# A change to a kernel

A Trainium2 kernel in raw Bass. Each change is traced through the code before it is run; then its result is given, and at the end why.

## The inputs

From the reference program:

~~~python
kernel_name = 'mk_conv_seq_d2_conv_nchw512_6b88d6'
~~~

The reference program's inputs, by name, type and shape:

~~~text
x: float32 [8, 512, 32, 32]
L0_conv_gn_weight: float32 [512]
L0_conv_gn_bias: float32 [512]
L0_conv_qkv_w: float32 [1536, 512]
L0_conv_qkv_b: float32 [1536]
L0_conv_out_w: float32 [512, 512]
L0_conv_out_b: float32 [512]
L1_conv_w_qkv: float32 [1536, 512, 1, 1]
L1_conv_w_dw: float32 [1536, 1, 5, 5]
L1_conv_w_pw: float32 [1536, 8, 1, 1]
L1_conv_w_proj: float32 [512, 1024, 1, 1]
~~~

## The kernel

This version passes the check below. Parts that the changes do not touch are left out, as marked.

~~~python
from contextlib import ExitStack
import numpy as np
import concourse.bass as bass
from concourse import mybir
P = 128
F32 = mybir.dt.float32
F32R = mybir.dt.float32r
ALU = mybir.AluOpType
ACT = mybir.ActivationFunctionType
AX_X = mybir.AxisListType.X
NB, C, H, W = 8, 512, 32, 32
L = H * W
CB = C // P
NHEAD, CH = 8, 64
PAIRS = NHEAD // 2
QB = L // P
GN_EPS = 1e-5
TAPS = 5
PAD = TAPS // 2
HP = H + 2 * PAD
DIM = 8
HEADS_SET = P // DIM
SETS = C // P
BLOCKS = 3 * SETS
ATT_EPS = 1e-15
HALF = 512
UNITS = NHEAD * QB
NW = P + HEADS_SET
FILL0 = 6
TAP_STEPS = TAPS * TAPS
CONV_STEPS = TAP_STEPS + 1
CHAIN = [1 if i < 3 else (0 if i % 2 else 1) for i in range(TAP_STEPS)]
CHUNK = [6, 5, 5, 5, 5]
def layer1_chunks():
    chunks = []
    for m in range(BLOCKS + 1):
        for r in range(len(CHUNK)):
            groups = []
            j, t = divmod(m, 3)
            if r == 0 and m > 0:
                groups += [("PW", m - 1, h) for h in range(2)]
            if r == 1 and m + 1 < BLOCKS:
                groups += [("P1", m + 1, h) for h in range(2)]
            if m < BLOCKS and t == 1:
                if r == 0:
                    groups += [("TK", j, h) for h in range(2)]
                if r == 2:
                    groups += [("TV", j, h) for h in range(2)]
                if r == 3:
                    groups += [("VK", 0, j)]
                if r == 4:
                    groups += [("NUM", 0, j, g) for g in range(3)]
            if m < BLOCKS and t == 2 and r == 1:
                groups += [("TB", 0, j, h) for h in range(2)]
            if t == 0 and m > 0:
                if r == 2:
                    groups += [("VK", 1, j - 1)]
                if r == 3:
                    groups += [("NUM", 1, j - 1, g) for g in range(3)]
                if r == 4:
                    groups += [("TB", 1, j - 1, h) for h in range(2)]
            lo = sum(CHUNK[:r])
            steps = [("CONV", m, i) for i in range(lo, lo + CHUNK[r])] if m < BLOCKS else []
            if groups or steps:
                chunks.append((groups, steps))
    return chunks
def timeline(l0, l1):
    chunks = layer1_chunks() if l1 else []
    total = len(chunks)
    done = [0]
    out = []
    def take(upto):
        part = ([], [])
        while done[0] < min(upto, total):
            g, s = chunks[done[0]]
            part[0].extend(g)
            part[1].extend(s)
            done[0] += 1
        return part
    if l1:
        out += [("P1", 0, 0), ("P1", 0, 1)]
    if l0:
        out += [("STATS",), ("MEAN",), ("VAR",)]
        first = [("V", i) for i in range(QB)] + [("QK", 0, t, h) for t in range(2) for h in range(2)]
        for i, step in enumerate(first):
            out.append(step)
            g, s = take((i + 1) * FILL0 // len(first))
            out += g + s
        out += [("S", 0), ("MAX", 0), ("EXP", 0)]
        for n in range(UNITS):
            g, s = take(FILL0 + -(-(n + 1) * (total - FILL0) // (UNITS - 1)))
            k = (len(s) + 1) // 2
            last_of_pair = n % (2 * QB) == 2 * QB - 1
            nxt = n + 1 < UNITS
            if nxt and last_of_pair:
                out += [("QK", (n + 1) // (2 * QB), t, h) for t in range(2) for h in range(2)]
            if n % 4 == 3:
                out.append(("RECIP", n // 4))
            if nxt:
                out += [("S", n + 1), ("MAX", n + 1)]
            out += s[:k] + g
            if nxt:
                out.append(("EXP", n + 1))
            if n % 4 == 0 and n > 0:
                out.append(("AV", n // 4 - 1))
            out.append(("T", n))
            out += s[k:]
        out.append(("AV", UNITS // 4 - 1))
    else:
        g, s = take(0)
    while done[0] < total:
        g, s = take(done[0] + 1)
        out += g + s
    if l1:
        out += [("PROJ", i) for i in range(2 * CB)]
    if l0:
        out += [("OUT", i) for i in range(2 * CB)]
    return out
GROUPS = ("P1", "MEAN", "VAR", "V", "QK", "PW", "TK", "TV", "VK", "NUM", "TB", "AV", "PROJ", "OUT")
def build(nc, x, w0qk, w0v, w0out, w1, wproj, pw, dw, gnw, gnb, qk_bias, v_bias, out_bias,
          identity, block_mask, head_mask, ones, out):
    STEPS = {f: timeline(*f) for f in ((True, False), (True, True), (False, True))}
    INDEX = {}
    for f, steps in STEPS.items():
        INDEX[f] = {s: i for i, s in enumerate([s for s in steps if s[0] in GROUPS])}
    G0, G1 = len(INDEX[True, False]), len(INDEX[False, True])
    assert len(INDEX[True, True]) == G0 + G1 and G0 % 2 == 0 and G1 % 2 == 0
    FIRST, BOTH, LAST = (True, False), (True, True), (False, True)
    ctx = ExitStack()
    with ctx:
        def sb(name, shape, dt=F32):
            return ctx.enter_context(nc.sbuf_tensor(name, shape, dt))
        def psum(name, shape):
            return ctx.enter_context(nc.psum_tensor(name, shape, F32))
        def sem(name):
            return ctx.enter_context(nc.semaphore(name))
        class Signal:
            def __init__(self, name, l0, l1, by=1):
                self.sem, self.l0, self.l1, self.by = sem(name), l0, l1, by
            def value(self, it, n):
                if isinstance(it, int):
                    k = self.l0 * min(it, NB) + self.l1 * max(it - 1, 0)
                    return (k + n) * self.by
                return it * ((self.l0 + self.l1) * self.by) + (n - self.l1) * self.by
        def positive(v):
            return not (isinstance(v, int) and v <= 0)
        w_small = sb("w_small", [P, CB, C])
# ... lines 148 to 166 left out
        probs = [sb(f"probs{i}", [P, L]) for i in range(2)]
        pt = sb("pt", [P, 2, QB, 2 * P])
        x1 = sb("x1", [P, CB, L])
# ... lines 170 to 190 left out
        gn_a = sb("gn_a", [P, CB])
        gn_nb = sb("gn_nb", [P, CB])
        wproj_sb = pt[:, :, :, :].rearrange("p a b c -> p (a b c)").rearrange("p (b n) -> p b n", b=2 * SETS)
        x_res = [probs[0][:, i * HALF:(i + 1) * HALF] for i in range(2)]
        y_out = [probs[1][:, i * HALF:(i + 1) * HALF] for i in range(2)]
        scores = [psum(f"scores{i}", [P, L]) for i in range(2)]
        pt_ps = psum("pt_ps", [P, QB, P])
        bank = [psum(f"bank{i}", [P, HALF]) for i in range(2)]
        const_in = sem("const_in")
        w0out_pre = sem("w0out_pre")
        setup_dve = sem("setup_dve")
        setup_pe = sem("setup_pe")
        x_in = Signal("x_in", 1, 0, 16)
        w0v_in = Signal("w0v_in", 1, 0, 16)
        w0qk_in = Signal("w0qk_in", PAIRS, 0, 16)
        w0out_in = Signal("w0out_in", 1, 0, 16)
        w1_in = Signal("w1_in", 0, SETS, 16)
        wproj_in = Signal("wproj_in", 0, 1, 16)
        x_res_in = [Signal(f"x_res_in{i}", CB, 0, 16) for i in range(2)]
        out_sent = [Signal(f"out_sent{i}", 0, CB, 16) for i in range(2)]
        product = Signal("product", G0, G1)
        emptied = [Signal(f"emptied{i}", G0 // 2, G1 // 2) for i in range(2)]
        scores_full = Signal("scores_full", UNITS, 0)
        max_done = Signal("max_done", UNITS, 0)
        bias_done = Signal("bias_done", UNITS, 0)
        exp_done = Signal("exp_done", UNITS, 0)
        pt_full = Signal("pt_full", UNITS, 0)
# ... lines 218 to 221 left out
        high_done = Signal("high_done", 4 * PAIRS, 0)
# ... lines 223 to 230 left out
        def products(f, it, step):
            return product.value(it, INDEX[f][step] + 1)
        def copies(f, it, *steps):
            last = {}
            for g in sorted(INDEX[f][s] for s in steps):
                last[g % 2] = g
            return [(b, emptied[b].value(it, g // 2 + 1)) for b, g in last.items()]
        block = ctx.enter_context(nc.Block())
        @block.sync
        def _(sp):
            for dst, src in ((pw_dense, pw), (dw_sb, dw), (gnw_sb, gnw), (gnb_sb, gnb), (qkb_sb, qk_bias),
                             (vb_sb, v_bias), (outb_sb, out_bias), (ident, identity), (bdmask, block_mask),
                             (hmask, head_mask), (mean_w, ones)):
                sp.dma_start(dst[:], src).then_inc(const_in, 16)
            def load_x(it):
                src = x[bass.ds(it, 1)] if not isinstance(it, int) else x[it:it + 1]
                sp.dma_start(u[:], src.rearrange("a (k p) t -> p (a k) t", p=P)).then_inc(x_in.sem, 16)
            def load_w0qk(j):
                sp.dma_start(w0qk_sb[:], w0qk[j]).then_inc(w0qk_in.sem, 16)
            def load_w1(j):
                sp.dma_start(w1_sb[:], w1[j]).then_inc(w1_in.sem, 16)
            load_x(0)
            sp.dma_start(w_small[:], w0v).then_inc(w0v_in.sem, 16)
            load_w0qk(0)
            load_w1(0)
            sp.dma_start(wproj_sb[:, 0:CB, :], w0out).then_inc(w0out_pre, 16)
            def iteration(it, f, more):
                l0, l1 = f
                if l0:
                    sp.wait_ge(product.sem, products(f, it, ("V", QB - 1)))
                    sp.dma_start(w_small[:], w0out).then_inc(w0out_in.sem, 16)
                for j in range(PAIRS):
                    if l0 and (j + 1 < PAIRS or more):
                        sp.wait_ge(product.sem, products(f, it, ("QK", j, 1, 1)))
                        load_w0qk((j + 1) % PAIRS)
                        if j + 1 == PAIRS:
                            load_x(it + 1)
                    if l1 and (j + 1 < SETS or l0):
                        sp.wait_ge(product.sem, products(f, it, ("P1", 3 * j + 2, 1)))
                        load_w1((j + 1) % SETS)
                if l1:
                    if l0:
                        sp.wait_ge(product.sem, products(f, it, ("AV", UNITS // 4 - 1)))
                    sp.dma_start(wproj_sb[:], wproj).then_inc(wproj_in.sem, 16)
                if l0:
                    for i in range(2 * CB):
                        if i < 2:
                            sp.wait_ge(pt_full.sem, pt_full.value(it, UNITS))
                        else:
                            for which, count in copies(f, it, ("OUT", i - 2)):
                                sp.wait_ge(emptied[which].sem, count)
                        ob, h = divmod(i, 2)
                        src = x[bass.ds(it, 1)] if not isinstance(it, int) else x[it:it + 1]
                        src = src[:, ob * P:(ob + 1) * P, h * HALF:(h + 1) * HALF]
                        sp.dma_start(x_res[i % 2], src.rearrange("a p t -> (a p) t"))\
                            .then_inc(x_res_in[i % 2].sem, 16)
                    if more:
                        sp.wait_ge(product.sem, products(f, it, ("OUT", 2 * CB - 1)))
                        sp.dma_start(w_small[:], w0v).then_inc(w0v_in.sem, 16)
            iteration(0, FIRST, True)
            with sp.Fori(1, NB - 1) as it:
                iteration(it, BOTH, True)
            iteration(NB - 1, BOTH, False)
            iteration(NB, LAST, False)
        @block.tensor
        def _(pe):
            mm = nc.tensor.matmul
            pe.wait_ge(const_in, 16 * 11)
            pe.wait_ge(w0out_pre, 16)
            for ob in range(CB):
                for j in range(PAIRS):
# ... lines 302 to 305 left out
            def group(it, f, step):
# ... lines 307 to 312 left out
                    pe.wait_ge(stats_done.sem, stats_done.value(it, 1 if kind == "MEAN" else 2))
                    rhs = mv[:, 0:1] if kind == "MEAN" else gn[:, 1:2]
                    last = mm(b[:, 0:1], mean_w[:], rhs, start=True, stop=True)
                elif kind == "V":
                    tb = step[1]
                    if tb == 0:
                        pe.wait_ge(u_ready.sem, u_ready.value(it, 1))
                        pe.wait_ge(w0v_in.sem, w0v_in.value(it, 1))
                    for k in range(CB):
                        last = mm(b[:], u[:, k, tb * P:(tb + 1) * P], w_small[:, k, :],
                                  start=(k == 0), stop=(k == CB - 1))
                elif kind == "QK":
                    _, j, t, h = step
                    if t == 0 and h == 0:
                        pe.wait_ge(w0qk_in.sem, w0qk_in.value(it, j + 1))
                    for k in range(CB):
                        last = mm(b[:], w0qk_sb[:, k, t, :], u[:, k, h * HALF:(h + 1) * HALF],
# ... lines 330 to 403 left out
                elif kind == "TB":
                    _, s, j, h = step
                    for which, count in copies(f, it, *[("NUM", s, j, g3) for g3 in ((0, 1) if h == 0 else (2,))]):
                        pe.wait_ge(emptied[which].sem, count)
                    for i in range(4):
                        last = nc.tensor.transpose(b[:, i * P:(i + 1) * P], num_t[:, 4 * h + i, :], ident[:])
                elif kind == "PROJ":
                    ob, h = divmod(step[1], 2)
                    if step[1] == 0:
                        pe.wait_ge(wproj_in.sem, wproj_in.value(it, 1))
                        for which, count in copies(f, it, *[("TB", s, j, hh) for s in range(2) for j in range(SETS) for hh in range(2)]):
                            pe.wait_ge(emptied[which].sem, count)
                    for k in range(2 * SETS):
                        last = mm(b[:], wproj_sb[:, k, ob * P:(ob + 1) * P], feat[:, k, h * HALF:(h + 1) * HALF],
                                  start=(k == 0), stop=(k == 2 * SETS - 1))
                last.then_inc(product.sem, 1)
            def iteration(it, f):
                for step in STEPS[f]:
                    if step[0] in GROUPS:
                        group(it, f, step)
                    elif step[0] == "S":
                        n = step[1]
                        j, qb, hd = n // (2 * QB), n // 2 % QB, n % 2
                        if positive(exp_done.value(it, n - 1)):
                            pe.wait_ge(exp_done.sem, exp_done.value(it, n - 1))
                        if n % (2 * QB) == 0:
                            for which, count in copies(f, it, *[("QK", j, t, h) for t in range(2) for h in range(2)]):
                                pe.wait_ge(emptied[which].sem, count)
                            pe.wait_ge(twice_done.sem, twice_done.value(it, 2 * j + 2))
                        for h in range(2):
                            for part in range(2):
                                last = mm(scores[hd][:, h * HALF:(h + 1) * HALF], q_st[:, hd, qb * P:(qb + 1) * P],
                                          k_st[:, hd, part, h * HALF:(h + 1) * HALF],
                                          start=(part == 0), stop=(part == 1))
                        last.then_inc(scores_full.sem, 1)
                    elif step[0] == "T":
                        n = step[1]
                        pe.wait_ge(exp_done.sem, exp_done.value(it, n + 1))
                        if positive(pt_copied.value(it, n)):
                            pe.wait_ge(pt_copied.sem, pt_copied.value(it, n))
                        for kb in range(QB):
                            last = nc.tensor.transpose(pt_ps[:, kb, :], probs[n % 2][:, kb * P:(kb + 1) * P], ident[:])
                        last.then_inc(pt_full.sem, 1)
            iteration(0, FIRST)
            with pe.Fori(1, NB) as it:
                iteration(it, BOTH)
            iteration(NB, LAST)
        @block.scalar
        def _(act):
            act.wait_ge(const_in, 16 * 11)
            def fn(dst, src, func, **kw):
                return nc.scalar.activation(dst, src, func, **kw)
            def iteration(it, f):
                for step in STEPS[f]:
                    kind = step[0]
                    g = INDEX[f].get(step)
                    if kind == "EXP":
                        n = step[1]
                        act.wait_ge(max_done.sem, max_done.value(it, n + 1))
                        fn(exp_bias[:, n % 4:n % 4 + 1], neg_max[:, n % 4:n % 4 + 1], ACT.Copy, scale=CH ** -0.5)\
                            .then_inc(bias_done.sem, 1)
                        act.wait_ge(bias_done.sem, bias_done.value(it, n + 1))
                        if n >= 2:
                            act.wait_ge(pt_full.sem, pt_full.value(it, n - 1))
                        fn(probs[n % 2][:], scores[n % 2][:], ACT.Exp, bias=exp_bias[:, n % 4:n % 4 + 1],
                           scale=CH ** -0.5, accum_out=row_sum[:, n % 16:n % 16 + 1]).then_inc(exp_done.sem, 1)
                    elif kind == "T":
                        n = step[1]
                        act.wait_ge(pt_full.sem, pt_full.value(it, n + 1))
                        fn(pt[:, n % 2, :, n // 2 % 2 * P:(n // 2 % 2 + 1) * P], pt_ps[:], ACT.Copy)\
                            .then_inc(pt_copied.sem, 1)
                    elif kind == "AV":
                        c = step[1]
                        act.wait_ge(inv_done.sem, inv_done.value(it, c + 1))
                        fn(inv_wide[:], inv_sum[:, c % 2, :].unsqueeze(2).broadcast_to((P, 4, CH)), ACT.Copy)\
                            .then_inc(wide_done.sem, 1)
                        act.wait_ge(product.sem, products(f, it, step))
                        if c > 0:
                            for which, count in copies(f, it, ("AV", c - 1)):
                                act.wait_ge(emptied[which].sem, count)
                        fn(inv_q[:], bank[g % 2][:, 2 * P:4 * P], ACT.Copy).then_inc(inv_q_done.sem, 1)
                    elif kind == "V":
                        act.wait_ge(product.sem, products(f, it, step))
                        tb = step[1]
                        fn(vy[:, 1:PAIRS + 1, tb * P:(tb + 1) * P],
# ... lines 489 to 534 left out
                        else:
                            last = fn(feat[:, SETS * step[1] + step[2], cols], src, ACT.Copy)
                        last.then_inc(emptied[g % 2].sem, 1)
                    elif kind == "PROJ":
                        i = step[1]
                        ob, h = divmod(i, 2)
                        for which, count in copies(f, it, step):
                            act.wait_ge(emptied[which].sem, count)
                        dst = out[bass.ds(it - 1, 1)] if not isinstance(it, int) else out[it - 1:it]
                        dst = dst[:, ob * P:(ob + 1) * P, h * HALF:(h + 1) * HALF]
                        act.dma_start(dst.rearrange("a p t -> (a p) t"), y_out[i % 2]).then_inc(out_sent[i % 2].sem, 16)
                        if i == 2 * CB - 1:
                            for s in out_sent:
                                act.wait_ge(s.sem, s.value(it, CB))
            iteration(0, FIRST)
            with act.Fori(1, NB) as it:
                iteration(it, BOTH)
            iteration(NB, LAST)
        @block.gpsimd
        def _(pool):
            pool.wait_ge(setup_dve, 1)
            with pool.Fori(0, NB) as it:
                pool.wait_ge(var_done.sem, it + 1)
                nc.gpsimd.tensor_tensor(gn[:, 3:4], gn[:, 4:5], gn[:, 5:6], ALU.pow).then_inc(std_done.sem, 1)
        @block.vector
        def _(dve):
# ... lines 561 to 574 left out
            def iteration(it, f):
                links = [0]
                def link(ins):
                    links[0] += 1
                    ins.then_inc(link_done.sem, 1)
                    dve.wait_ge(link_done.sem, link_done.value(it, links[0]))
                for step in STEPS[f]:
                    kind = step[0]
                    g = INDEX[f].get(step)
                    if kind == "MAX":
                        n = step[1]
                        dve.wait_ge(scores_full.sem, scores_full.value(it, n + 1))
                        v.tensor_reduce(neg_max[:, n % 4:n % 4 + 1], scores[n % 2][:], AX_X, ALU.max, negate=True)\
                            .then_inc(max_done.sem, 1)
# ... lines 589 to 613 left out
                                dve.wait_ge(product.sem, products(f, it, ("PW", m - 2, 1)))
# ... lines 615 to 629 left out
                    elif kind == "VAR":
# ... lines 631 to 638 left out
                        for k in range(CB):
# ... lines 640 to 642 left out
                            else:
                                link(v.tensor_scalar(u[:, k, :], u[:, k, :], gn_a[:, k:k + 1], gn_nb[:, k:k + 1],
                                                     ALU.mult, ALU.subtract))
                        v.tensor_copy(gn[:, 0:1], bank[g % 2][:, 0:1]).then_inc(emptied[g % 2].sem, 1)
                        v.tensor_copy(mv[:, 0:1], gn_a[:, 0:1]).then_inc(u_ready.sem, 1)
                    elif kind == "QK":
                        _, j, t, h = step
                        dve.wait_ge(high_done.sem, high_done.value(it, 4 * j + 2 * t + h + 1))
                        cols = slice(h * HALF, (h + 1) * HALF)
                        for hd in range(2):
                            high = (q_st[0:CH, hd, cols] if t == 0 else k_st[0:CH, hd, 0, cols]).bitcast(F32)
# ... lines 654 to 687 left out
                    elif kind == "PROJ":
                        i = step[1]
                        ob, h = divmod(i, 2)
                        dve.wait_ge(product.sem, products(f, it, step))
                        if i >= 2:
                            dve.wait_ge(out_sent[i % 2].sem, out_sent[i % 2].value(it, i // 2))
                        v.tensor_tensor(y_out[i % 2], bank[g % 2][:], x1[:, ob, h * HALF:(h + 1) * HALF], ALU.add)\
                            .then_inc(emptied[g % 2].sem, 1)
                    elif kind == "OUT":
                        i = step[1]
                        ob, h = divmod(i, 2)
                        dve.wait_ge(product.sem, products(f, it, step))
                        dve.wait_ge(x_res_in[i % 2].sem, x_res_in[i % 2].value(it, i // 2 + 1))
                        v.scalar_tensor_tensor(x1[:, ob, h * HALF:(h + 1) * HALF], bank[g % 2][:], outb2[:, ob:ob + 1],
                                               x_res[i % 2], ALU.add, ALU.add).then_inc(emptied[g % 2].sem, 1)
                assert links[0] == (LINKS0 if f[0] else 0) + (LINKS1 if f[1] else 0), links
            iteration(0, FIRST)
            with dve.Fori(1, NB) as it:
                iteration(it, BOTH)
            iteration(NB, LAST)
def kernel(x, L0_conv_gn_weight, L0_conv_gn_bias, L0_conv_qkv_w, L0_conv_qkv_b, L0_conv_out_w, L0_conv_out_b,
           L1_conv_w_qkv, L1_conv_w_dw, L1_conv_w_pw, L1_conv_w_proj):
    import concourse.bacc as bacc
    from concourse.bass_utils import run_bass_kernel_spmd
    def lay(a):
        return np.ascontiguousarray(a)
    def per_block(a):
        return lay(np.asarray(a).reshape(-1, P).T)
    x, qkv_w, qkv_b = np.asarray(x), np.asarray(L0_conv_qkv_w), np.asarray(L0_conv_qkv_b)
    w_t = qkv_w.T.reshape(CB, P, 3, PAIRS, P)
    order = np.arange(3 * C).reshape(SETS, HEADS_SET, 3, DIM).transpose(0, 2, 1, 3).reshape(-1)
    w1 = np.asarray(L1_conv_w_qkv).reshape(3 * C, C)[order].reshape(SETS, 3, P, CB, P)
    bias = qkv_b[:2 * C].reshape(2, NHEAD, CH).transpose(2, 1, 0)
    arrays = {
        "x": lay(x.reshape(NB, C, L)),
        "w0qk": lay(w_t[:, :, 0:2].transpose(3, 1, 0, 2, 4)),
        "w0v": lay(w_t[:, :, 2].reshape(CB, P, C).transpose(1, 0, 2)),
        "w0out": lay(np.asarray(L0_conv_out_w).T.reshape(CB, P, C).transpose(1, 0, 2)),
        "w1": lay(w1.transpose(0, 4, 3, 1, 2)),
        "wproj": lay(np.asarray(L1_conv_w_proj).reshape(C, 2 * C).T.reshape(2 * SETS, P, C).transpose(1, 0, 2)),
        "pw": lay(np.asarray(L1_conv_w_pw).reshape(3 * C, DIM)[order].reshape(BLOCKS, HEADS_SET, DIM, DIM)
                  .transpose(1, 3, 0, 2).reshape(P, BLOCKS, DIM)),
        "dw": lay(np.asarray(L1_conv_w_dw).reshape(3 * C, TAPS * TAPS)[order].reshape(BLOCKS, P, -1)
                  .transpose(1, 0, 2)),
        "gnw": per_block(L0_conv_gn_weight),
        "gnb": per_block(L0_conv_gn_bias),
        "qk_bias": lay(np.concatenate([bias, bias], 0)),
        "v_bias": per_block(qkv_b[2 * C:]),
        "out_bias": per_block(L0_conv_out_b),
        "identity": np.eye(P, dtype=np.float32),
        "block_mask": np.kron(np.eye(HEADS_SET), np.ones((DIM, DIM))).astype(np.float32),
        "head_mask": np.kron(np.eye(HEADS_SET), np.ones((DIM, 1))).astype(np.float32),
        "ones": np.full((P, P), 1.0 / P, np.float32),
    }
    nc = bacc.Bacc("TRN2", target_bir_lowering=False, num_devices=1, dynamic_dma_scratch_size=1024)
    args = {n: nc.dram_tensor(f"in_{n}", a.shape, F32, kind="ExternalInput").ap() for n, a in arrays.items()}
    out = nc.dram_tensor("out_0", (NB, C, L), F32, kind="ExternalOutput").ap()
    build(nc, out=out, **args)
    r = run_bass_kernel_spmd(nc, [{f"in_{n}": a for n, a in arrays.items()}], core_ids=[0])
    return r.results[0]["out_0"].reshape(NB, C, H, W)
~~~

## The check

Each version is built for the chip and then run in the instruction-level simulator with its race detector on. The run must end, and the outputs must be finite and agree with the reference within bounds. A version can fail by a data race, a semaphore race, a deadlock, NaN or inf, wrong values, a read of memory that it has not written, or a refusal by the build. The simulator fills memory that was never written with NaN and refuses most reads of bytes that still belong to an earlier tile.

## Change 1, to the kernel above

~~~diff
--- before.py
+++ after.py
@@ -26,7 +26,7 @@
 HALF = 512
 UNITS = NHEAD * QB
 NW = P + HEADS_SET
-FILL0 = 6
+FILL_FIRST, FILL_LAST = 20, 5
 TAP_STEPS = TAPS * TAPS
 CONV_STEPS = TAP_STEPS + 1
 CHAIN = [1 if i < 3 else (0 if i % 2 else 1) for i in range(TAP_STEPS)]
@@ -34,98 +34,121 @@
 def layer1_chunks():
     chunks = []
     for m in range(BLOCKS + 1):
-        for r in range(len(CHUNK)):
-            groups = []
-            j, t = divmod(m, 3)
-            if r == 0 and m > 0:
-                groups += [("PW", m - 1, h) for h in range(2)]
-            if r == 1 and m + 1 < BLOCKS:
-                groups += [("P1", m + 1, h) for h in range(2)]
-            if m < BLOCKS and t == 1:
-                if r == 0:
-                    groups += [("TK", j, h) for h in range(2)]
-                if r == 2:
-                    groups += [("TV", j, h) for h in range(2)]
-                if r == 3:
-                    groups += [("VK", 0, j)]
-                if r == 4:
-                    groups += [("NUM", 0, j, g) for g in range(3)]
-            if m < BLOCKS and t == 2 and r == 1:
-                groups += [("TB", 0, j, h) for h in range(2)]
-            if t == 0 and m > 0:
-                if r == 2:
-                    groups += [("VK", 1, j - 1)]
-                if r == 3:
-                    groups += [("NUM", 1, j - 1, g) for g in range(3)]
-                if r == 4:
-                    groups += [("TB", 1, j - 1, h) for h in range(2)]
+        j, t = divmod(m, 3)
+        window = [[] for _ in CHUNK]
+        if t != 2 and m < BLOCKS:
+            window[1].append(("P1", m + 1, 0))
+            window[3].append(("P1", m + 1, 1))
+        if t == 1:
+            window[0] += [("PW", m - 1, 0), ("PW", m - 1, 1), ("TK", j, 0)]
+            window[1] += [("TK", j, 1)]
+            if m > 1:
+                window[2] += [("TB", 1, j - 1, h) for h in range(2)]
+            window[4] += [("TV", j, 0), ("TV", j, 1)]
+        if t == 2:
+            window[0] += [("VK", 0, j)]
+            window[1] += [("NUM", 0, j, 0), ("NUM", 0, j, 1)]
+            window[2] += [("NUM", 0, j, 2), ("PW", m - 1, 0)]
+            window[3] += [("PW", m - 1, 1)]
+            if m + 1 < BLOCKS:
+                window[2].insert(1, ("P1", m + 1, 0))
+                window[3].insert(0, ("P1", m + 1, 1))
+            window[4] += [("TB", 0, j, h) for h in range(2)]
+        if t == 0 and m > 0:
+            last = m == BLOCKS
+            window[0] += [("PW", m - 1, 0), ("PW", m - 1, 1)]
+            window[2] += [("VK", 1, j - 1)]
+            window[3] += [("NUM", 1, j - 1, 0)]
+            window[4] += [("NUM", 1, j - 1, 1), ("NUM", 1, j - 1, 2)]
+            if last:
+                window[4] += [("TB", 1, j - 1, h) for h in range(2)]
+        for r, groups in enumerate(window):
             lo = sum(CHUNK[:r])
             steps = [("CONV", m, i) for i in range(lo, lo + CHUNK[r])] if m < BLOCKS else []
             if groups or steps:
                 chunks.append((groups, steps))
     return chunks
-def timeline(l0, l1):
+GROUPS = ("P1", "MEAN", "VAR", "V", "QK", "PW", "TK", "TV", "VK", "NUM", "TB", "AV", "PROJ", "OUT")
+BY_VECTOR = ("VK", "NUM", "PROJ", "OUT")
+def timeline(l0, l1, l2):
     chunks = layer1_chunks() if l1 else []
-    total = len(chunks)
-    done = [0]
-    out = []
+    done, out = [0], []
+    def add(groups, steps):
+        steps, late = list(steps), []
+        per = -(-len(steps) // max(1, len(groups)))
+        for g in groups:
+            out.append(g)
+            part, steps = steps[:per], steps[per:]
+            out.extend(part[:1])
+            out.extend(late)
+            late = [("COPY", g)] if g[0] in BY_VECTOR else []
+            out.extend(part[1:])
+        out.extend(steps[:1] + late + steps[1:])
     def take(upto):
-        part = ([], [])
-        while done[0] < min(upto, total):
-            g, s = chunks[done[0]]
-            part[0].extend(g)
-            part[1].extend(s)
+        groups, steps = [], []
+        while done[0] < min(upto, len(chunks)):
+            groups += chunks[done[0]][0]
+            steps += chunks[done[0]][1]
             done[0] += 1
-        return part
+        return groups, steps
     if l1:
         out += [("P1", 0, 0), ("P1", 0, 1)]
     if l0:
-        out += [("STATS",), ("MEAN",), ("VAR",)]
-        first = [("V", i) for i in range(QB)] + [("QK", 0, t, h) for t in range(2) for h in range(2)]
-        for i, step in enumerate(first):
-            out.append(step)
-            g, s = take((i + 1) * FILL0 // len(first))
-            out += g + s
+        out.append(("STATS",))
+    first = [("PROJ", i) for i in range(2 * CB)] if l2 else []
+    if l0:
+        first.insert(min(1, len(first)), ("MEAN",))
+        first.insert(min(3, len(first)), ("VAR",))
+        first += [("V", i) for i in range(QB)] + [("QK", 0, t, h) for t in (1, 0) for h in range(2)]
+    for i, step in enumerate(first):
+        g, s = take((i + 1) * FILL_FIRST // len(first))
+        add([step] + g, s)
+    if l0:
         out += [("S", 0), ("MAX", 0), ("EXP", 0)]
+        rest = len(chunks) - done[0] - FILL_LAST
+        begun = done[0]
         for n in range(UNITS):
-            g, s = take(FILL0 + -(-(n + 1) * (total - FILL0) // (UNITS - 1)))
-            k = (len(s) + 1) // 2
-            last_of_pair = n % (2 * QB) == 2 * QB - 1
+            g, s = take(begun + (n + 1) * rest // UNITS if l1 else 0)
             nxt = n + 1 < UNITS
-            if nxt and last_of_pair:
-                out += [("QK", (n + 1) // (2 * QB), t, h) for t in range(2) for h in range(2)]
+            if nxt and n % (2 * QB) == 2 * QB - 1:
+                out += [("QK", (n + 1) // (2 * QB), t, h) for t in (1, 0) for h in range(2)]
+            if nxt:
+                out.append(("S", n + 1))
+            k = len(s) // 2
+            add(g[:len(g) // 2], s[:k])
+            if nxt:
+                out.append(("MAX", n + 1))
+            add(g[len(g) // 2:], s[k:-1])
             if n % 4 == 3:
-                out.append(("RECIP", n // 4))
-            if nxt:
-                out += [("S", n + 1), ("MAX", n + 1)]
-            out += s[:k] + g
+                out += [("RECIP", n // 4), ("WIDE", n // 4)]
+            if n % 4 == 0 and n > 0:
+                out.append(("AV", n // 4 - 1))
             if nxt:
                 out.append(("EXP", n + 1))
+            out += s[-1:] if k or s else []
             if n % 4 == 0 and n > 0:
-                out.append(("AV", n // 4 - 1))
+                out.append(("COPY", ("AV", n // 4 - 1)))
             out.append(("T", n))
-            out += s[k:]
-        out.append(("AV", UNITS // 4 - 1))
-    else:
-        g, s = take(0)
-    while done[0] < total:
+        out += [("AV", UNITS // 4 - 1), ("COPY", ("AV", UNITS // 4 - 1))]
+        for i in range(2 * CB):
+            g, s = take(done[0] + 1 if i % 2 else 0)
+            add([("OUT", i)] + g, s)
+    while done[0] < len(chunks):
         g, s = take(done[0] + 1)
-        out += g + s
-    if l1:
-        out += [("PROJ", i) for i in range(2 * CB)]
-    if l0:
-        out += [("OUT", i) for i in range(2 * CB)]
+        add(g, s)
     return out
-GROUPS = ("P1", "MEAN", "VAR", "V", "QK", "PW", "TK", "TV", "VK", "NUM", "TB", "AV", "PROJ", "OUT")
 def build(nc, x, w0qk, w0v, w0out, w1, wproj, pw, dw, gnw, gnb, qk_bias, v_bias, out_bias,
           identity, block_mask, head_mask, ones, out):
-    STEPS = {f: timeline(*f) for f in ((True, False), (True, True), (False, True))}
+    FLAGS = [(True, False, False), (True, True, False), (True, True, True), (False, True, True), (False, False, True)]
+    BEGIN, SECOND, STEADY, DRAIN, END = FLAGS
+    STEPS = {f: timeline(*f) for f in FLAGS}
     INDEX = {}
     for f, steps in STEPS.items():
         INDEX[f] = {s: i for i, s in enumerate([s for s in steps if s[0] in GROUPS])}
-    G0, G1 = len(INDEX[True, False]), len(INDEX[False, True])
-    assert len(INDEX[True, True]) == G0 + G1 and G0 % 2 == 0 and G1 % 2 == 0
-    FIRST, BOTH, LAST = (True, False), (True, True), (False, True)
+    G0, G2 = len(INDEX[BEGIN]), len(INDEX[END])
+    G1 = len(INDEX[SECOND]) - G0
+    assert len(INDEX[STEADY]) == G0 + G1 + G2 and G0 % 2 == 0 and G1 % 2 == 0 and G2 % 2 == 0
+    x1_dram = nc.dram_tensor("x1_dram", (NB, C, L), F32, kind="Internal").ap()
     ctx = ExitStack()
     with ctx:
         def sb(name, shape, dt=F32):
@@ -135,13 +158,13 @@
         def sem(name):
             return ctx.enter_context(nc.semaphore(name))
         class Signal:
-            def __init__(self, name, l0, l1, by=1):
-                self.sem, self.l0, self.l1, self.by = sem(name), l0, l1, by
+            def __init__(self, name, l0, l1, l2=0, by=1):
+                self.sem, self.l0, self.l1, self.l2, self.by = sem(name), l0, l1, l2, by
             def value(self, it, n):
                 if isinstance(it, int):
-                    k = self.l0 * min(it, NB) + self.l1 * max(it - 1, 0)
+                    k = self.l0 * min(it, NB) + self.l1 * min(max(it - 1, 0), NB) + self.l2 * max(it - 2, 0)
                     return (k + n) * self.by
-                return it * ((self.l0 + self.l1) * self.by) + (n - self.l1) * self.by
+                return it * ((self.l0 + self.l1 + self.l2) * self.by) + (n - self.l1 - 2 * self.l2) * self.by
         def positive(v):
             return not (isinstance(v, int) and v <= 0)
         w_small = sb("w_small", [P, CB, C])
@@ -191,7 +214,7 @@
         gn_a = sb("gn_a", [P, CB])
         gn_nb = sb("gn_nb", [P, CB])
         wproj_sb = pt[:, :, :, :].rearrange("p a b c -> p (a b c)").rearrange("p (b n) -> p b n", b=2 * SETS)
-        x_res = [probs[0][:, i * HALF:(i + 1) * HALF] for i in range(2)]
+        res = [probs[0][:, i * HALF:(i + 1) * HALF] for i in range(2)]
         y_out = [probs[1][:, i * HALF:(i + 1) * HALF] for i in range(2)]
         scores = [psum(f"scores{i}", [P, L]) for i in range(2)]
         pt_ps = psum("pt_ps", [P, QB, P])
@@ -200,16 +223,17 @@
         w0out_pre = sem("w0out_pre")
         setup_dve = sem("setup_dve")
         setup_pe = sem("setup_pe")
-        x_in = Signal("x_in", 1, 0, 16)
-        w0v_in = Signal("w0v_in", 1, 0, 16)
-        w0qk_in = Signal("w0qk_in", PAIRS, 0, 16)
-        w0out_in = Signal("w0out_in", 1, 0, 16)
-        w1_in = Signal("w1_in", 0, SETS, 16)
-        wproj_in = Signal("wproj_in", 0, 1, 16)
-        x_res_in = [Signal(f"x_res_in{i}", CB, 0, 16) for i in range(2)]
-        out_sent = [Signal(f"out_sent{i}", 0, CB, 16) for i in range(2)]
-        product = Signal("product", G0, G1)
-        emptied = [Signal(f"emptied{i}", G0 // 2, G1 // 2) for i in range(2)]
+        x_in = Signal("x_in", 1, 0, 0, 16)
+        w0v_in = Signal("w0v_in", 1, 0, 0, 16)
+        w0qk_in = Signal("w0qk_in", PAIRS, 0, 0, 16)
+        w0out_in = Signal("w0out_in", 1, 0, 0, 16)
+        w1_in = Signal("w1_in", 0, SETS, 0, 16)
+        wproj_in = Signal("wproj_in", 0, 1, 0, 16)
+        res_in = [Signal(f"res_in{i}", CB, 0, CB, 16) for i in range(2)]
+        x1_sent = Signal("x1_sent", 1, 0, 0, 16)
+        out_sent = [Signal(f"out_sent{i}", 0, 0, CB, 16) for i in range(2)]
+        product = Signal("product", G0, G1, G2)
+        emptied = [Signal(f"emptied{i}", G0 // 2, G1 // 2, G2 // 2) for i in range(2)]
         scores_full = Signal("scores_full", UNITS, 0)
         max_done = Signal("max_done", UNITS, 0)
         bias_done = Signal("bias_done", UNITS, 0)
@@ -254,44 +278,61 @@
             load_w0qk(0)
             load_w1(0)
             sp.dma_start(wproj_sb[:, 0:CB, :], w0out).then_inc(w0out_pre, 16)
+            def image(t, i):
+                return t[i:i + 1] if isinstance(i, int) else t[bass.ds(i, 1)]
+            def load_res(it, f, src, kind, i):
+                if i >= 2:
+                    for which, count in copies(f, it, (kind, i - 2)):
+                        sp.wait_ge(emptied[which].sem, count)
+                ob, h = divmod(i, 2)
+                src = src[:, ob * P:(ob + 1) * P, h * HALF:(h + 1) * HALF]
+                sp.dma_start(res[i % 2], src.rearrange("a p t -> (a p) t")).then_inc(res_in[i % 2].sem, 16)
             def iteration(it, f, more):
-                l0, l1 = f
+                l0, l1, l2 = f
+                last_image = it - 2 if isinstance(it, int) else sp.snap(it - 2)
+                if l2:
+                    if not l0:
+                        sp.wait_ge(product.sem, product.value(it, 0))
+                    sp.wait_ge(x1_sent.sem, x1_sent.value(it - 1, 0))
+                    for i in range(2 * CB):
+                        load_res(it, f, image(x1_dram, last_image), "PROJ", i)
+                loads = []
                 if l0:
-                    sp.wait_ge(product.sem, products(f, it, ("V", QB - 1)))
-                    sp.dma_start(w_small[:], w0out).then_inc(w0out_in.sem, 16)
-                for j in range(PAIRS):
-                    if l0 and (j + 1 < PAIRS or more):
-                        sp.wait_ge(product.sem, products(f, it, ("QK", j, 1, 1)))
-                        load_w0qk((j + 1) % PAIRS)
-                        if j + 1 == PAIRS:
+                    loads.append((("V", QB - 1), "w0out", 0))
+                    loads += [(("QK", j, 0, 1), "w0qk", j + 1) for j in range(PAIRS) if j + 1 < PAIRS or more]
+                if l1:
+                    loads += [(("P1", 3 * j + 2, 1), "w1", j + 1) for j in range(SETS) if j + 1 < SETS or l0]
+                for user, what, j in sorted(loads, key=lambda load: INDEX[f][load[0]]):
+                    sp.wait_ge(product.sem, products(f, it, user))
+                    if what == "w0out":
+                        sp.dma_start(w_small[:], w0out).then_inc(w0out_in.sem, 16)
+                    elif what == "w1":
+                        load_w1(j % SETS)
+                    else:
+                        load_w0qk(j % PAIRS)
+                        if j == PAIRS:
                             load_x(it + 1)
-                    if l1 and (j + 1 < SETS or l0):
-                        sp.wait_ge(product.sem, products(f, it, ("P1", 3 * j + 2, 1)))
-                        load_w1((j + 1) % SETS)
                 if l1:
                     if l0:
                         sp.wait_ge(product.sem, products(f, it, ("AV", UNITS // 4 - 1)))
+                    elif l2:
+                        sp.wait_ge(product.sem, products(f, it, ("PROJ", 2 * CB - 1)))
                     sp.dma_start(wproj_sb[:], wproj).then_inc(wproj_in.sem, 16)
                 if l0:
+                    sp.wait_ge(pt_full.sem, pt_full.value(it, UNITS))
                     for i in range(2 * CB):
-                        if i < 2:
-                            sp.wait_ge(pt_full.sem, pt_full.value(it, UNITS))
-                        else:
-                            for which, count in copies(f, it, ("OUT", i - 2)):
-                                sp.wait_ge(emptied[which].sem, count)
-                        ob, h = divmod(i, 2)
-                        src = x[bass.ds(it, 1)] if not isinstance(it, int) else x[it:it + 1]
-                        src = src[:, ob * P:(ob + 1) * P, h * HALF:(h + 1) * HALF]
-                        sp.dma_start(x_res[i % 2], src.rearrange("a p t -> (a p) t"))\
-                            .then_inc(x_res_in[i % 2].sem, 16)
+                        load_res(it, f, image(x, it), "OUT", i)
                     if more:
-                        sp.wait_ge(product.sem, products(f, it, ("OUT", 2 * CB - 1)))
+                        for which, count in copies(f, it, ("OUT", 2 * CB - 1)):
+                            sp.wait_ge(emptied[which].sem, count)
                         sp.dma_start(w_small[:], w0v).then_inc(w0v_in.sem, 16)
-            iteration(0, FIRST, True)
-            with sp.Fori(1, NB - 1) as it:
-                iteration(it, BOTH, True)
-            iteration(NB - 1, BOTH, False)
-            iteration(NB, LAST, False)
+            iteration(0, BEGIN, True)
+            iteration(1, SECOND, True)
+            with sp.Fori(2, NB - 1) as it:
+                iteration(it, STEADY, True)
+            iteration(NB - 1, STEADY, False)
+            iteration(NB, DRAIN, False)
+            iteration(NB + 1, END, False)
         @block.tensor
         def _(pe):
             mm = nc.tensor.matmul
@@ -323,7 +364,7 @@
                                   start=(k == 0), stop=(k == CB - 1))
                 elif kind == "QK":
                     _, j, t, h = step
-                    if t == 0 and h == 0:
+                    if t == 1 and h == 0:
                         pe.wait_ge(w0qk_in.sem, w0qk_in.value(it, j + 1))
                     for k in range(CB):
                         last = mm(b[:], w0qk_sb[:, k, t, :], u[:, k, h * HALF:(h + 1) * HALF],
@@ -410,9 +451,10 @@
                 elif kind == "PROJ":
                     ob, h = divmod(step[1], 2)
                     if step[1] == 0:
-                        pe.wait_ge(wproj_in.sem, wproj_in.value(it, 1))
-                        for which, count in copies(f, it, *[("TB", s, j, hh) for s in range(2) for j in range(SETS) for hh in range(2)]):
-                            pe.wait_ge(emptied[which].sem, count)
+                        pe.wait_ge(wproj_in.sem, wproj_in.value(it, 0))
+                        if not f[1]:
+                            for i in range(2):
+                                pe.wait_ge(emptied[i].sem, emptied[i].value(it, 0))
                     for k in range(2 * SETS):
                         last = mm(b[:], wproj_sb[:, k, ob * P:(ob + 1) * P], feat[:, k, h * HALF:(h + 1) * HALF],
                                   start=(k == 0), stop=(k == 2 * SETS - 1))
@@ -444,10 +486,12 @@
                         for kb in range(QB):
                             last = nc.tensor.transpose(pt_ps[:, kb, :], probs[n % 2][:, kb * P:(kb + 1) * P], ident[:])
                         last.then_inc(pt_full.sem, 1)
-            iteration(0, FIRST)
-            with pe.Fori(1, NB) as it:
-                iteration(it, BOTH)
-            iteration(NB, LAST)
+            iteration(0, BEGIN)
+            iteration(1, SECOND)
+            with pe.Fori(2, NB) as it:
+                iteration(it, STEADY)
+            iteration(NB, DRAIN)
+            iteration(NB + 1, END)
         @block.scalar
         def _(act):
             act.wait_ge(const_in, 16 * 11)
@@ -463,6 +507,9 @@
                         fn(exp_bias[:, n % 4:n % 4 + 1], neg_max[:, n % 4:n % 4 + 1], ACT.Copy, scale=CH ** -0.5)\
                             .then_inc(bias_done.sem, 1)
                         act.wait_ge(bias_done.sem, bias_done.value(it, n + 1))
+                        if n == 1 and f[2]:
+                            for sent in out_sent:
+                                act.wait_ge(sent.sem, sent.value(it, CB))
                         if n >= 2:
                             act.wait_ge(pt_full.sem, pt_full.value(it, n - 1))
                         fn(probs[n % 2][:], scores[n % 2][:], ACT.Exp, bias=exp_bias[:, n % 4:n % 4 + 1],
@@ -472,11 +519,13 @@
                         act.wait_ge(pt_full.sem, pt_full.value(it, n + 1))
                         fn(pt[:, n % 2, :, n // 2 % 2 * P:(n // 2 % 2 + 1) * P], pt_ps[:], ACT.Copy)\
                             .then_inc(pt_copied.sem, 1)
-                    elif kind == "AV":
+                    elif kind == "WIDE":
                         c = step[1]
                         act.wait_ge(inv_done.sem, inv_done.value(it, c + 1))
                         fn(inv_wide[:], inv_sum[:, c % 2, :].unsqueeze(2).broadcast_to((P, 4, CH)), ACT.Copy)\
                             .then_inc(wide_done.sem, 1)
+                    elif kind == "AV":
+                        c = step[1]
                         act.wait_ge(product.sem, products(f, it, step))
                         if c > 0:
                             for which, count in copies(f, it, ("AV", c - 1)):
@@ -535,21 +584,28 @@
                         else:
                             last = fn(feat[:, SETS * step[1] + step[2], cols], src, ACT.Copy)
                         last.then_inc(emptied[g % 2].sem, 1)
-                    elif kind == "PROJ":
-                        i = step[1]
+                    elif step[0] == "COPY" and step[1][0] == "PROJ":
+                        i = step[1][1]
                         ob, h = divmod(i, 2)
-                        for which, count in copies(f, it, step):
+                        for which, count in copies(f, it, step[1]):
                             act.wait_ge(emptied[which].sem, count)
-                        dst = out[bass.ds(it - 1, 1)] if not isinstance(it, int) else out[it - 1:it]
+                        dst = out[bass.ds(it - 2, 1)] if not isinstance(it, int) else out[it - 2:it - 1]
                         dst = dst[:, ob * P:(ob + 1) * P, h * HALF:(h + 1) * HALF]
                         act.dma_start(dst.rearrange("a p t -> (a p) t"), y_out[i % 2]).then_inc(out_sent[i % 2].sem, 16)
-                        if i == 2 * CB - 1:
-                            for s in out_sent:
-                                act.wait_ge(s.sem, s.value(it, CB))
-            iteration(0, FIRST)
-            with act.Fori(1, NB) as it:
-                iteration(it, BOTH)
-            iteration(NB, LAST)
+                    elif step == ("COPY", ("OUT", 2 * CB - 1)):
+                        for which, count in copies(f, it, ("OUT", 2 * CB - 2), ("OUT", 2 * CB - 1)):
+                            act.wait_ge(emptied[which].sem, count)
+                        dst = x1_dram[bass.ds(it, 1)] if not isinstance(it, int) else x1_dram[it:it + 1]
+                        act.dma_start(dst.rearrange("a (k p) t -> p (a k) t", p=P), x1[:]).then_inc(x1_sent.sem, 16)
+                if not f[0] and f[2]:
+                    for sent in out_sent:
+                        act.wait_ge(sent.sem, sent.value(it, CB))
+            iteration(0, BEGIN)
+            iteration(1, SECOND)
+            with act.Fori(2, NB) as it:
+                iteration(it, STEADY)
+            iteration(NB, DRAIN)
+            iteration(NB + 1, END)
         @block.gpsimd
         def _(pool):
             pool.wait_ge(setup_dve, 1)
@@ -579,6 +635,10 @@
                     ins.then_inc(link_done.sem, 1)
                     dve.wait_ge(link_done.sem, link_done.value(it, links[0]))
                 for step in STEPS[f]:
+                    if step[0] in BY_VECTOR or step[0] == "AV":
+                        continue
+                    if step[0] == "COPY":
+                        step = step[1]
                     kind = step[0]
                     g = INDEX[f].get(step)
                     if kind == "MAX":
@@ -647,7 +707,7 @@
                         v.tensor_copy(mv[:, 0:1], gn_a[:, 0:1]).then_inc(u_ready.sem, 1)
                     elif kind == "QK":
                         _, j, t, h = step
-                        dve.wait_ge(high_done.sem, high_done.value(it, 4 * j + 2 * t + h + 1))
+                        dve.wait_ge(high_done.sem, high_done.value(it, 4 * j + 2 * (1 - t) + h + 1))
                         cols = slice(h * HALF, (h + 1) * HALF)
                         for hd in range(2):
                             high = (q_st[0:CH, hd, cols] if t == 0 else k_st[0:CH, hd, 0, cols]).bitcast(F32)
@@ -691,20 +751,26 @@
                         dve.wait_ge(product.sem, products(f, it, step))
                         if i >= 2:
                             dve.wait_ge(out_sent[i % 2].sem, out_sent[i % 2].value(it, i // 2))
-                        v.tensor_tensor(y_out[i % 2], bank[g % 2][:], x1[:, ob, h * HALF:(h + 1) * HALF], ALU.add)\
+                        dve.wait_ge(res_in[i % 2].sem, res_in[i % 2].value(it, i // 2 + 1))
+                        v.tensor_tensor(y_out[i % 2], bank[g % 2][:], res[i % 2], ALU.add)\
                             .then_inc(emptied[g % 2].sem, 1)
                     elif kind == "OUT":
                         i = step[1]
                         ob, h = divmod(i, 2)
                         dve.wait_ge(product.sem, products(f, it, step))
-                        dve.wait_ge(x_res_in[i % 2].sem, x_res_in[i % 2].value(it, i // 2 + 1))
+                        before = CB if f[2] else 0
+                        dve.wait_ge(res_in[i % 2].sem, res_in[i % 2].value(it, before + i // 2 + 1))
+                        if i == 0 and f[1]:
+                            dve.wait_ge(x1_sent.sem, x1_sent.value(it, 0))
                         v.scalar_tensor_tensor(x1[:, ob, h * HALF:(h + 1) * HALF], bank[g % 2][:], outb2[:, ob:ob + 1],
-                                               x_res[i % 2], ALU.add, ALU.add).then_inc(emptied[g % 2].sem, 1)
+                                               res[i % 2], ALU.add, ALU.add).then_inc(emptied[g % 2].sem, 1)
                 assert links[0] == (LINKS0 if f[0] else 0) + (LINKS1 if f[1] else 0), links
-            iteration(0, FIRST)
-            with dve.Fori(1, NB) as it:
-                iteration(it, BOTH)
-            iteration(NB, LAST)
+            iteration(0, BEGIN)
+            iteration(1, SECOND)
+            with dve.Fori(2, NB) as it:
+                iteration(it, STEADY)
+            iteration(NB, DRAIN)
+            iteration(NB + 1, END)
 def kernel(x, L0_conv_gn_weight, L0_conv_gn_bias, L0_conv_qkv_w, L0_conv_qkv_b, L0_conv_out_w, L0_conv_out_b,
            L1_conv_w_qkv, L1_conv_w_dw, L1_conv_w_pw, L1_conv_w_proj):
     import concourse.bacc as bacc
~~~

### Trace

1. The diff in order:
   - `FILL0` becomes `FILL_FIRST, FILL_LAST = 20, 5`.
   - `layer1_chunks` places P1, PW, TK, TV, VK, NUM and TB in new windows.
   - `timeline` gains `l2`, `COPY` and `WIDE` steps, PROJ at the start of an iteration, QK with t=1 first, and OUT mixed with the last chunks.
   - `FLAGS` names five iteration kinds; `x1_dram` is new; `Signal` gains `l2`.
   - `res` (probs[0]) holds both residuals; `res_in` and `out_sent` are recounted, and `x1_sent` is new.
   - SP reloads residuals for PROJ and sorts its weight loads.
   - PE changes the w0qk wait and the PROJ waits.
   - ACT gets the out_sent wait at n=1, `WIDE`, and the stores of y_out and x1.
   - DVE handles COPY steps, high_done order and the new residual waits.
   - Parts of `group` and of the ACT and DVE iterations are left out.

2. Are the counts right? For a register `it`, `value` is it*(l0+l1+l2) + n - l1 - 2*l2. At it=2, n=0 that is 2*l0+l1, and the integer form gives 2*l0 + 1*l1 + 0. They agree. At it=9 (END) the integer form gives 8*l0 + 8*l1 + 7*l2, matching eight layer-0, eight layer-1 and seven earlier PROJ passes.

3. Is `x1_dram` read before it is written? SP waits `x1_sent.value(it - 1, 0)` and reads image it-2. At it=2: 16, so image 0 has landed. At it=8: 112, images 0 to 6, and image 6 is read. At it=9: 128, image 7. The full increments arrive first, so the data is in DRAM.

4. Can x1 be overwritten while its store is in flight? At OUT 0 the vector engine waits `x1_sent.value(it, 0)`, all stores of earlier iterations. The store itself waits the emptied counts of OUT 6 and OUT 7, on both banks. Closed.

5. Can `res` be reloaded too early? With `more`, SP waits the copy of OUT 7, and the copy of OUT 6 precedes it in the strict FIFO of VectorE. At it=8 no such wait exists, only `product.value(it, 0)`. The last products of STEADY are NUM 1, NUM 2, TB 0, TB 1; TB waits for the vector copies of NUM, which come after COPY OUT 7 on that queue. That orders the reload. The end of DRAIN has the same tail for PROJ 7.

6. Can EXP damage the residual or y_out? EXP 0 writes probs[0] after max_done, which the vector engine raises after its PROJ copies. EXP 1 writes probs[1] after both `out_sent` counts. PROJ 0's wproj wait at it=2 is 16, the load issued in iteration 1; T copies over `pt` only after later PE work. No fault in these aliases.

7. Do delayed copies deadlock? With groups g and g+1, `add` emits COPY g after g+1 and before g+2. PE group g+2 is the first that reuses the bank, so the vector engine can reach COPY g first. With no CONV steps, `per` is 0 and `late` is still flushed after each following group and at the end. AV has its own COPY after `s[-1:]`; WIDE c stands at n=4c+3 ahead of AV c. QK order (1,0) matches `2 * (1 - t)`, and the w0qk reload waits on (0,1), the last one. No cycle appears.

8. Chunk counts: m=0 to 11 give five each, 60; m=12 gives windows 0, 2, 3, 4, four more, so 64. In STEADY, 20 go in the first phase, 64-20-5=39 in the unit loop, four beside OUT 1, 3, 5, 7, and one in the final loop. The last P1 is in m=10, before OUT overwrites x1.

9. PROJ of image it-2 now runs beside layer 1 of image it-1, and both use `feat`. Does TB overwrite `feat` before PROJ has read it? The printed copy writes `feat[:, SETS*step[1] + step[2], cols]`, with no image parity. PROJ reads `feat[:, k, h*HALF:...]` for all k in 0..7. So all eight PROJ steps must precede TB(0,0,h).
   The first TB is in m=2, window 4: chunk index 14.
   STEADY: `first` has 8+2+8+4=22 entries, and PROJ 7 is entry 9. Chunks through it: 10*20//22=9, indices 0 to 8. Index 14 comes later. Clean.
   SECOND and END: one has no PROJ, the other no chunks. Clean.

10. DRAIN, (False, True, True): `first` is only the eight PROJ steps, so the fill is (i+1)*20//8: 2, 5, 7, 10, 12, 15, 17, 20. At i=5, `take(15)` returns chunks 12, 13, 14. The emitted order is PROJ 5, groups of those chunks ending in TB(0,0,0), TB(0,0,1), then PROJ 6, PROJ 7. These TB steps belong to image 7, while PROJ 6 and 7 still project image 6.

11. Is that a race or an ordered overwrite? TB(0,0,0) has group index g, TB(0,0,1) g+1, PROJ 6 g+2, PROJ 7 g+3. The bank-reuse wait sits in the omitted start of `group`, but the emptied counts are built for it: PROJ 6 takes TB 0's bank and must follow TB 0's copy, which is the write to `feat`. PROJ 7 likewise follows TB 1's copy. The TB copies follow the TB products, hence PROJ 0 to 5. So the accesses are ordered, in the wrong order: PROJ 6 and 7 read block k=0 from image 7.

12. Effect: ob=3, both halves, of output image 6 (channels 384 to 511, all 1024 positions) sum seven feature blocks of image 6 and one of image 7. All numbers are finite and initialised. No later step rewrites that output. Whether it exceeds the bound depends on the size of the projection against the residual, which is not printed; one of eight blocks in a full output block is a large part of it.

13. Weighing: the counts, DRAM round trip, aliases and delayed copies hold. The fault in DRAIN is met on every schedule and needs no race. The forecast is finite wrong values in image 6; a race would need the bank waits to be missing, and a pass would need loose bounds.

Verdict before the run: it gives wrong values (chance of passing: 10 in 100).

### Result

The version failed with a data race.

~~~text
RaceCondition: Single-core race (core 0)
WRITE(probs1) without proper synchronization with prior op READ(probs1) that updates out_sent0 to 448, but this WRITE only waited on out_sent0 >= 432. The prior op is SDMA packets on HWDGE queue of Activation (qActDynamicHW) engines 0,1,2,3,4,5,6,7,8,9,10,11,12,13,14,15 (#62 on engine 0).
Prior Instruction I-10279 : ACT DMACopy wait:S[emptied0]>=631 out=[dt.float32@out_0_set+3538944:[[1024, 128], [1, 512]]] in=[dt.float32@probs1_set:[[1024, 128], [1, 512]]] queue=qActDynamicHW mode=Copy oob_is_err=True cce_op=AluOpType.bypass single_packet=False ant_dge_precooked=True  update:S[out_sent0]+=16
Current Instruction I-14928 : DVE TensorTensor wait:S[res_in0]>=976 out=[dt.float32@probs1_set:[[1024, 128], [1, 512]]] in=[dt.float32@bank0_set:[[512, 128], [1, 512]], dt.float32@probs0_set:[[1024, 128], [1, 512]]] op=AluOpType.add  update:S[emptied0]++1
~~~

## Trying a fix

Each iteration with PROJ adds 4*16 = 64 to `out_sent0`. The store's offset 3538944 is image 6.75, so it is PROJ 6 of image 6 in DRAIN, raising the count to 448. The write's `res_in0>=976` is load 61: PROJ 0 in END. DVE's last wait was DRAIN's PROJ 6, 432. `if i >= 2` skips PROJ 0 and 1; STEADY relies on EXP 1's wait, and the change moved DRAIN's wait to an ACT tail that orders nothing on DVE. DVE, the writer, must wait for the earlier iteration's stores, for both halves of `y_out`. Step 10's separate fault also stands: DRAIN's fill puts TB(0,0,h) before PROJ 6 and 7. Halving that fill stops it at chunk 9, before chunk 14.

~~~diff
--- before.py
+++ after.py
@@ -102,5 +102,5 @@
         first += [("V", i) for i in range(QB)] + [("QK", 0, t, h) for t in (1, 0) for h in range(2)]
     for i, step in enumerate(first):
-        g, s = take((i + 1) * FILL_FIRST // len(first))
+        g, s = take((i + 1) * (FILL_FIRST if l0 else FILL_FIRST // 2) // len(first))
         add([step] + g, s)
     if l0:
@@ -750,5 +750,5 @@
                         ob, h = divmod(i, 2)
                         dve.wait_ge(product.sem, products(f, it, step))
-                        if i >= 2:
+                        if i >= 2 or not f[0]:
                             dve.wait_ge(out_sent[i % 2].sem, out_sent[i % 2].value(it, i // 2))
                         dve.wait_ge(res_in[i % 2].sem, res_in[i % 2].value(it, i // 2 + 1))
~~~

In END, PROJ 0 and 1 now wait for 448 on their own semaphores, and in DRAIN for 384; those stores are already queued, so no cycle arises. DRAIN's fill becomes 1, 2, 3, 5, 6, 7, 8, 10, so every PROJ precedes TB at chunk 14, and no merged batch crosses a CONV block. Group counts are unchanged. The remaining risk is a left-out wait that the new DRAIN order upsets, or a fault in END that the race hid. Chance of passing: 83 in 100.

The patched version passed the check.

The pass confirms that the race is gone with both hunks in place; the patched version was not run on a chip. The `out_sent` wait cures it for both halves of `y_out`. In DRAIN that wait is redundant, since EXP 1's wait already covers those stores. The fill hunk gives up part of DRAIN's overlap of PROJ with layer 1; no run tested it alone, so no run shows that the check needs it.

## Why change 1 failed

The Trainium skill's DMA page states that only the full completion count shows that a DMA has finished. An engine that rewrites its source must therefore be ordered after that count. Before the change, layer-1 TB copies on ACT stood between its store wait and the next PROJ pass. END has none. On a chip nothing guarantees the order, but most of DRAIN's layer-1 work lies between store and write, so harm is unclear (not run).

The trace in hindsight. Step 6 went wrong. It closed "No fault in these aliases" after testing `probs[1]` only against EXP 1. The write by the next PROJ pass was never tested, and step 13 repeated that the aliases hold. Its statement that a race would need the bank waits to be missing is false as well: the reported race is between a store's read of `y_out` and the next write there, and what is missing is a wait on `out_sent`. Walking DRAIN and END, the two neighbouring iterations without EXP, shows the gap.

Steps 10 and 11 found another ordering: in the printed order of DRAIN, TB(0,0,h) of image 7 comes before PROJ 6 and 7 of image 6. The patched version puts every PROJ first. The failing run printed a race and no comparison of outputs, so step 13's forecast that this ordering fails the check was not borne out by any run, and the pass does not show that the reordering was needed.

Step 11 puts PROJ 7 at g+3, which is wrong: the fill after PROJ 6 (chunks 15 and 16) emits PW(2,0), PW(2,1) and P1(4,0) first, so PROJ 7 is g+6. It still comes after both TB steps. In step 9, PROJ 7 is at index 9, and the fill through it is 10*20//22 = 9; the step's conclusion for STEADY survives.

To carry over. When a pipeline gains prologue and drain iterations, follow each reused staging buffer from its last DMA in one kind of iteration to its first write in the next, and check that the writing engine itself is ordered after that DMA's full completion count, especially where the protecting wait hangs on a step the drain lacks.
